# A change to a kernel

A Trainium2 kernel in raw Bass. Each change is traced through the code before it is run; then its result is given, and at the end why.

## The inputs

The reference program's inputs, by name, type and shape:

~~~text
x: float32 [32, 64, 256]
ctx_2048: float32 [32, 64, 256]
mask_BxS2_bf1: bool [32, 64]
L0_xattn_ln1_w: float32 [256]
L0_xattn_ln1_b: float32 [256]
L0_xattn_q_w: float32 [256, 256]
L0_xattn_q_b: float32 [256]
L0_xattn_k_w: float32 [256, 256]
L0_xattn_k_b: float32 [256]
L0_xattn_v_w: float32 [256, 256]
L0_xattn_v_b: float32 [256]
L0_xattn_cproj_w: float32 [256, 256]
L0_xattn_cproj_b: float32 [256]
L0_xattn_ln2_w: float32 [256]
L0_xattn_ln2_b: float32 [256]
L0_xattn_fc_w: float32 [256, 1024]
L0_xattn_fc_b: float32 [1024]
L0_xattn_proj_w: float32 [1024, 256]
L0_xattn_proj_b: float32 [256]
~~~

## The kernel

This version passes the check below. Parts that the changes do not touch are left out, as marked.

~~~python
from contextlib import ExitStack
import numpy as np
import concourse.bass as bass
from concourse import mybir
F32 = mybir.dt.float32
F32R = mybir.dt.float32r
BF16 = mybir.dt.bfloat16
U8 = mybir.dt.uint8
ALU = mybir.AluOpType
ACT = mybir.ActivationFunctionType
AX = mybir.AxisListType
P = 128
B, S, D, H = 32, 64, 256, 16
HD = D // H
INNER = 4 * D
N = B * S
KC = D // P
MB = INNER // P
GT = 256
TT = GT // P
G = N // GT
BG = GT // S
HP = H // 2
EPS = 1e-5
SCALE = 1.0 / float(np.sqrt(np.float32(HD)))
MASKED = -(2.0 ** 100)
PARTS = 3
N_PARTS = 2
Q_SLOTS = (0, 0, 0, 1, 1, 2)
K_SLOTS = (0, 1, 2, 0, 1, 0)
MASK_ROW = HD * len(Q_SLOTS)
SCORE_ROWS = MASK_ROW + 1
SHIFT_ROWS = SCORE_ROWS + N_PARTS
SLOTS = len(Q_SLOTS)
LOADS = SLOTS + 1
FC_CHUNKS = MB // 2
PAIR_OF_ONES = float(np.array([0x3F803F80], np.uint32).view(np.float32)[0])
COLS = {"ln1_w": 0, "ln1_b": 2, "q_b": 4, "k_b": 6, "v_b": 8, "ln2_w": 10, "ln2_b": 12, "fc_b": 14}
N_COLS = 14 + MB
class Group:
    def __init__(self, j, c):
        self.j, self.c = j, c
        self.slot = c % 2
    def count(self, per_group, k=0):
        const = per_group * self.c + k
        if isinstance(self.j, int):
            return 2 * per_group * self.j + const
        return self.j * (2 * per_group) + const
    def loads(self, per_load, before=0):
        const = per_load * (self.c // 2 + 1 - before)
        if isinstance(self.j, int):
            return per_load * self.j + const
        return self.j * per_load + const
    def start(self):
        return self.count(GT)
def wait(eng, sem, value):
    if isinstance(value, int) and value <= 0:
        return
    eng.wait_ge(sem, value)
def build(nc, x, ctx_t, mask, cols, cproj_b, proj_b, q_w, k_w, v_w, cproj_w, fc_w, proj_w, out):
# ... lines 61 to 64 left out
    with ExitStack() as stack:
        def sb(name, shape, dt=F32):
            return stack.enter_context(nc.sbuf_tensor(name, shape, dt))
        def psum(name, shape, dt=F32):
            return stack.enter_context(nc.psum_tensor(name, shape, dt))
        def sem(name):
            return stack.enter_context(nc.semaphore(name))
# ... lines 72 to 139 left out
        bank0 = psum("bank0", [P, 2, 256])
        bank1 = psum("bank1", [P, 2, 256])
        scores = psum("scores", [P, 2, 512])
        bank4 = psum("bank4", [P, 2, 256])
        bank5 = psum("bank5", [P, 2, 256])
        bank6 = psum("bank6", [P, 2, 256])
        bank7 = psum("bank7", [P, 2, KC, P])
        n_turn_ps = bank4[:, 0, 0:KC * P]
        n_t_ps = bank4[0:N_PARTS * H // KC, 0, 0:KC * P]
        w_loaded = {n: sem(f"w_loaded_{n}") for n in ("q", "k", "v", "c", "fc", "proj")}
        col_loaded = sem("col_loaded")
        cb_loaded = sem("cb_loaded")
# ... lines 152 to 167 left out
        vb_repeated = sem("vb_repeated")
        w_high = {n: sem(f"w_high_{n}") for n in ("q", "k", "v", "c", "fc", "proj")}
        w_split = {n: sem(f"w_split_{n}") for n in ("q", "k", "v", "c", "fc", "proj")}
        bias_summed = sem("bias_summed")
        bias_ready = sem("bias_ready")
# ... lines 173 to 190 left out
        z_high = sem("z_high")
        n_kept = sem("n_kept")
        exped = sem("exped")
        o_high = sem("o_high")
# ... lines 195 to 198 left out
        n_split = sem("n_split")
        hid_made = sem("hid_made")
        st2_made = sem("st2_made")
        mv2_made = sem("mv2_made")
# ... lines 203 to 207 left out
        z_made = sem("z_made")
        k_left = sem("k_left")
        q_left = sem("q_left")
        recip_made = sem("recip_made")
        o_made = sem("o_made")
        z_split = sem("z_split")
        z2_split = sem("z2_split")
        g_high = sem("g_high")
        g_split = sem("g_split")
# ... lines 217 to 226 left out
        def ctx_parts(a):
            return (z2_hi, z2_lo) if a.c == 1 else (ctx_hi, ctx_lo)
        def in_tiles(ap):
            return ap.rearrange("p (t w) -> p t w", t=TT)
        def k_bank(a):
            return bank4 if a.c == 1 else bank0
        def q_bank(a):
            return bank5 if a.c == 1 else bank1
        def hid_bank(g, p):
            return bank5[:, p, :] if g.c == 0 else (bank1, bank5)[p][:, 0, :]
        def first_full(c):
            return c.c == 0
        def late(g):
            return isinstance(g.j, int) and g.count(1) >= G - 2
        def is_last(g):
            return late(g) and g.count(1) == G - 1
        def weigh_bank(g, p):
            if g.c == 0 and p:
                return bank4.rearrange("p w (k t) -> p w k t", k=KC)
            return bank7
        def fc_bank(g, m):
            return (bank5, bank6)[m % 2] if late(g) else (bank4, bank5)[m % 2]
        def mlp_out(g, t):
            if is_last(g) and t:
                return bank7[:, 0, :, :].rearrange("p k t -> p (k t)")
            return (bank4 if late(g) else bank6)[:, t, :]
        def run_steps(eng, first_step, second_step, full_step, last_attention, last_mlp):
            first_step(Group(0, 0))
# ... lines 255 to 261 left out
        def _(sp):
            def stack_mask(g):
                sp.dma_start(k_stack[g.slot][MASK_ROW:MASK_ROW + 1].rearrange("r h t m w -> r h (t m w)"),
                             mask_rows[g.c:g.c + 1].rearrange("r t m w -> r (t m w)").unsqueeze(1)
                             .broadcast_to([1, H // KC, KC * GT])) \
                  .then_inc(stacked[g.slot], 16)
# ... lines 268 to 281 left out
            def first_step(a):
                load_ctx(Group(0, 2))
                load_w("fc", fc_raw, fc_w)
                sp.wait_ge(mask_ready, 1)
                sp.wait_ge(stacks_set[0], 16)
# ... lines 287 to 297 left out
            def store(c):
                sp.wait_ge(y_made, c.count(1, 1))
                sp.dma_start(out_rows[:, bass.ds(c.count(TT), TT), :], y[c.slot][:]).then_inc(stored[c.slot], 16)
            def full_step(a, b, c, ahead=True):
                if ahead:
                    load_x(Group(a.j, a.c + 1))
                    load_ctx(Group(a.j, a.c + 1))
                sp.wait_ge(shifted, a.count(4, -4))
                stack_mask(a)
                stack_parts(a)
                store(c)
            def load_x(g):
                wait(sp, z_made, g.count(1, -2))
                wait(sp, xb_made, g.count(1, -2))
                sp.dma_start(x_in[g.c % 3][:], x_rows[:, bass.ds(g.count(TT), TT), :]).then_inc(x_loaded[g.c % 3], 16)
            def load_ctx(g):
                wait(sp, ctx_split, g.count(1, -1))
                sp.dma_start(ctx_in[g.slot][:],
                             ctx_v[:, :, bass.ds(g.start(), GT)]).then_inc(ctx_loaded[g.slot], 16)
            def load_w(name, dst, w):
                sp.dma_start(dst[:], w.rearrange("(k p) n -> p k n", p=P)).then_inc(w_loaded[name], 16)
            def load_row(dst, v, loaded):
                sp.dma_start(dst[:], v.rearrange("(a n) -> a n", a=1).broadcast_to([P, D])).then_inc(loaded, 16)
# ... lines 321 to 341 left out
        def _(pool):
            gp = nc.gpsimd
            gp.memset(ident[:], 0.0).then_inc(idents_zeroed, 1)
            gp.memset(ident_b[:], 0.0).then_inc(idents_zeroed, 1)
            gp.memset(power[:], -0.5)
            gp.memset(one_rows[:], 1.0).then_inc(one_rows_set, 1)
            pool.wait_ge(idents_zeroed, 2)
            for t in (ident, ident_b):
                gp.affine_select(out=t[:], in_=t[:], compare_op=ALU.not_equal, fill=1.0, base=0,
                                 pattern=[[-1, P]], channel_multiplier=1).then_inc(idents_ready, 1)
            def rest_of_ctx(a):
                pool.wait_ge(ctx_loaded[a.slot], a.loads(16))
                pool.wait_ge(ctx_high, a.count(1, 1))
                gp.tensor_tensor(ctx_lo[:], ctx_in[a.slot][:], ctx_hi[:].bitcast(F32),
                                 ALU.subtract).then_inc(ctx_split, 1)
            def scale_1(a):
                pool.wait_ge(var1_made, a.count(1, 1))
                wait(pool, z_made, a.count(1))
                gp.tensor_tensor(rs1[:], ve1[:], power[:], ALU.pow).then_inc(rs1_made, 1)
            def x_and_bias(a):
                pool.wait_ge(x_loaded[a.c % 3], 16 * (a.c // 3 + 1))
                wait(pool, hid_made, a.count(2, -2))
                gp.tensor_tensor(xb[a.slot][:], x_in[a.c % 3][:],
                                 c_bias[:].unsqueeze(1).broadcast_to([P, TT, D]), ALU.add).then_inc(xb_made, 1)
            def rest_of_w(name):
                pool.wait_ge(w_high[name], 1)
                gp.tensor_tensor(w_lo[name][:], w_raw[name][:], w_hi[name][:].bitcast(F32),
                                 ALU.subtract).then_inc(w_split[name], 1)
            def third_k(a):
                third(a, "k", k_second, k_third)
            def third_q(a):
                third(a, "q", q_second, q_third)
            def first_step(a):
                for bd in v_bd:
                    gp.memset(bd[:], 0.0).then_inc(v_zeroed, 1)
                pool.wait_ge(idents_ready, 2)
                pool.wait_ge(v_zeroed, 2)
                scale_1(a)
                rest_of_w("v")
                scale_1(Group(0, 1))
                third_k(a)
                third_q(a)
                scale_1(Group(0, 2))
            def second_step(a, b):
                third_k(a)
                third_q(a)
                rest_of_ctx(Group(0, 2))
                rest_of_w("c")
                pool.wait_ge(bias_ready, 3)
                x_and_bias(b)
                third_k(Group(0, 2))
                third_q(Group(0, 2))
                rest_of_o(b, 0)
                rest_of_o(b, 1)
                row_scale(b, 0)
                x_and_bias(a)
                row_scale(b, 1)
                pool.wait_ge(w_high["proj"], 1)
                gp.tensor_tensor(proj_lo[:], proj_raw[:], proj_hi[:].bitcast(F32),
                                 ALU.subtract).then_inc(w_split["proj"], 1)
            def full_step(a, b, c, ahead=True):
                if not first_full(c):
                    third_k(a)
                    third_q(a)
                keep_hidden(c, 0)
                keep_hidden(c, 1)
                x_and_bias(a)
                if ahead:
                    scale_1(Group(a.j, a.c + 1))
                rest_of_o(b, 0)
                if ahead:
                    rest_of_ctx(Group(a.j, a.c + 1))
                rest_of_o(b, 1)
                row_scale(b, 0)
                row_scale(b, 1)
            def last_attention(b, c):
                pool.wait_ge(z2_made, c.count(2, 2))
                keep_hidden(c, 0)
                keep_hidden(c, 1)
                rest_of_o(b, 0)
                rest_of_o(b, 1)
                row_scale(b, 0)
                row_scale(b, 1)
            def last_mlp(c):
                pool.wait_ge(z2_made, c.count(2, 2))
                keep_hidden(c, 0)
                keep_hidden(c, 1)
            def third(g, n, second, made):
                pool.wait_ge(second, g.count(1, 1))
                wait(pool, stacked[g.slot], g.loads(16 * LOADS, before=1))
                gp.tensor_tensor(part[n, 2][g.slot][:], rest[n][:], part[n, 1][g.slot][:],
                                 ALU.subtract).then_inc(made, 1)
            def row_scale(g, p):
                pool.wait_ge(var2_made, g.count(2, p + 1))
                gp.tensor_tensor(rs2[:, p:p + 1], ve2[:, p:p + 1], power[:, 0:1], ALU.pow).then_inc(rs2_made, 1)
            def keep_hidden(g, p):
                pool.wait_ge(hid_made, g.count(2, p + 1))
                if p == 0:
                    wait(pool, y_made, g.count(1, -1))
                pool.wait_ge(pb_loaded, 16)
                gp.tensor_tensor(hb[g.slot][:, p, :], hid[:, p, :], pb_rows[:], ALU.add).then_inc(hb_made, 1)
            def rest_of_o(g, p):
                pool.wait_ge(o_high, g.count(2, p + 1))
                wait(pool, projected, g.count(2, p))
                gp.tensor_tensor(o_lo[:], o[:], o_hi[:].bitcast(F32), ALU.subtract).then_inc(o_split, 1)
            run_steps(pool, first_step, second_step, full_step, last_attention, last_mlp)
        @block.scalar
        def _(act):
            sc = nc.scalar
            def fetch_table(func):
                sc.activation(table_scratch[:], one_rows[0:1, 0:1], func)
            def lead(g, n, made, bank, bias, first):
                act.wait_ge(made, g.count(1, 1))
                wait(act, stacked[g.slot], g.loads(16 * LOADS, before=1))
                for m in range(KC):
# ... lines 457 to 459 left out
            def second(g, n, left, made):
                act.wait_ge(left, g.count(1, 1))
                sc.copy(part[n, 1][g.slot][:], rest[n][:]).then_inc(made, 1)
            def keep_maxima(g, p):
                act.wait_ge(n_turned, g.count(2, p + 1))
                wait(act, n_stacked[p], g.count(16))
                sc.copy(n_t[p][:], n_t_ps).then_inc(n_kept, 1)
            def stack_maxima(g, p):
                act.wait_ge(n_kept, g.count(2, p + 1))
                act.dma_start(q_stack[g.slot][SCORE_ROWS:SHIFT_ROWS, :, p, :, :]
                              .rearrange("r h m w -> r h (m w)"), n_t[p][:]) \
                   .then_inc(n_stacked[p], 16)
            def exp(g, p):
                wait(act, weighed, g.count(2, p - 1))
                for s in range(2):
                    act.wait_ge(shifted, g.count(4, 2 * p + s + 1))
                    sc.activation(probs[p][:, 4 * s:4 * s + 4, :, :],
                                  scores[:, s, :].rearrange("p (h b q) -> p h b q", h=4, b=2),
                                  ACT.Exp, scale=SCALE).then_inc(exped, 1)
            def o_lead(g, p):
                act.wait_ge(o_made, g.count(2, p + 1))
                wait(act, projected, g.count(2, p))
                sc.copy(o_hi[:], o[:]).then_inc(o_high, 1)
# ... lines 483 to 488 left out
            def high(dst, src, count):
                sc.copy(dst[:], src[:]).then_inc(count, 1)
            def high_of_ctx(a):
                act.wait_ge(ctx_loaded[a.slot], a.loads(16))
                if a.c > 1:
                    act.wait_ge(v_made, 1 if a.c == 2 else a.c)
                high(ctx_parts(a)[0], ctx_in[a.slot], ctx_high)
            def high_of_z2(c):
                act.wait_ge(z2_turned, c.count(1, 1))
                if first_full(c):
                    act.wait_ge(v_made, 2)
                wait(act, fc_made, c.count(4))
                high(z2_hi, bank0, z2_high)
            def keep_v(a, zeroed=False):
                act.wait_ge(v_made, a.count(1, 1))
                if zeroed:
                    act.wait_ge(v_zeroed, 2)
                wait(act, weighed, a.count(2, -2))
                for b in range(2):
                    for par in range(2):
                        last = sc.copy(
                            v_bd[a.slot][S * par:S * par + S, :, :, par, :]
                            .rearrange("p (t b) h d -> p t b h d", b=2)[:, :, b, :, :],
                            bank6[S * b:S * b + S, :, :].rearrange("p t (h w d) -> p t h w d", w=2,
                                                                   d=HD)[:, :, :, par, :])
                last.then_inc(v_kept, 1)
            def high_of_z(a):
                act.wait_ge(z_turned, a.count(1, 1))
                wait(act, q_made, a.count(1))
                high(z_hi, q_bank(a), z_high)
            def lead_k(a):
                lead(a, "k", k_made, k_bank(a), col[:, COLS["k_b"]:COLS["k_b"] + KC], k_lead)
            def lead_q(a):
                lead(a, "q", q_made, q_bank(a), q_bias, q_lead)
            def second_k(a):
                second(a, "k", k_left, k_second)
            def second_q(a):
                second(a, "q", q_left, q_second)
            def set_stack(s):
                act.dma_start(stack_kq[s][MASK_ROW:SHIFT_ROWS].rearrange("r h s t m w -> r (h s) (t m w)"),
                              one_rows[:].unsqueeze(1).broadcast_to([SHIFT_ROWS - MASK_ROW, H, KC * GT])) \
                   .then_inc(stacks_set[s], 16)
            def scaled_high(name, dst, src, scale):
                for k in range(KC):
                    last = sc.activation(dst[:, k, :], src[:, k, :], ACT.Copy,
                                         scale=col[:, COLS[scale] + k:COLS[scale] + k + 1])
                last.then_inc(w_high[name], 1)
            def first_step(a):
                act.dma_start(ctx_in[0][:], ctx_v[:, :, 0:GT]).then_inc(ctx_loaded[0], 16)
                act.dma_start(w_raw["k"][:], k_w.rearrange("(k p) n -> p k n", p=P)).then_inc(w_loaded["k"], 16)
                act.wait_ge(one_rows_set, 1)
                fetch_table(ACT.Exp)
                for s in range(2):
                    set_stack(s)
                high_of_ctx(a)
                act.wait_ge(w_loaded["k"], 16)
                high(w_hi["k"], w_raw["k"], w_high["k"])
                act.wait_ge(w_loaded["q"], 16)
                act.wait_ge(col_loaded, 16)
                scaled_high("q", w_hi["q"], w_raw["q"], "ln1_w")
                high_of_z(a)
                act.wait_ge(w_loaded["v"], 16)
                high(w_hi["v"], w_raw["v"], w_high["v"])
                high_of_ctx(Group(0, 1))
                lead_k(a)
                act.wait_ge(bias_ready, 1)
                lead_q(a)
                second_k(a)
                second_q(a)
                high_of_z(Group(0, 1))
                keep_v(a, zeroed=True)
            def second_step(a, b):
                lead_k(a)
                lead_q(a)
                second_k(a)
                second_q(a)
                high_of_ctx(Group(0, 2))
                act.wait_ge(w_loaded["fc"], 16)
                for k in range(KC):
                    sc.activation(fc_hi[:, k, :], fc_raw[:, k, :], ACT.Copy,
                                  scale=col[:, COLS["ln2_w"] + k:COLS["ln2_w"] + k + 1]).then_inc(w_high["fc"], 1)
                keep_v(a, zeroed=True)
                keep_maxima(b, 0)
                stack_maxima(b, 0)
                high_of_z(Group(0, 2))
                keep_maxima(b, 1)
                stack_maxima(b, 1)
                act.wait_ge(w_loaded["c"], 16)
                high(w_hi["c"], w_raw["c"], w_high["c"])
                lead_k(Group(0, 2))
                exp(b, 0)
                lead_q(Group(0, 2))
                exp(b, 1)
                second_k(Group(0, 2))
                second_q(Group(0, 2))
                o_lead(b, 0)
                keep_maxima(a, 0)
                stack_maxima(a, 0)
                o_lead(b, 1)
                act.wait_ge(w_loaded["proj"], 16)
                high(proj_hi, proj_raw, w_high["proj"])
            def full_step(a, b, c, ahead=True):
                fetch_table(ACT.Exp)
                if not first_full(c):
                    lead_k(a)
                keep_maxima(b, 1)
                stack_maxima(b, 1)
                if not first_full(c):
                    lead_q(a)
                exp(b, 0)
                if not first_full(c):
                    second_k(a)
                high_of_z2(c)
                if not first_full(c):
                    second_q(a)
                exp(b, 1)
                fetch_table(ACT.Gelu_apprx_tanh)
                if first_full(c):
                    act.wait_ge(bias_ready, 2)
                chunk(c, 0)
                keep_v(a)
                o_lead(b, 0)
                chunk(c, 1)
                if ahead:
                    high_of_ctx(Group(a.j, a.c + 1))
                chunk(c, 2)
                o_lead(b, 1)
                chunk(c, 3)
                keep_maxima(a, 0)
                stack_maxima(a, 0)
                if ahead:
                    high_of_z(Group(a.j, a.c + 1))
            def last_attention(b, c):
                fetch_table(ACT.Exp)
                keep_maxima(b, 1)
                stack_maxima(b, 1)
                exp(b, 0)
                high_of_z2(c)
                exp(b, 1)
                fetch_table(ACT.Gelu_apprx_tanh)
                chunk(c, 0)
                o_lead(b, 0)
                chunk(c, 1)
                chunk(c, 2)
                o_lead(b, 1)
                chunk(c, 3)
            def last_mlp(c):
                high_of_z2(c)
                for m in range(FC_CHUNKS):
                    chunk(c, m)
            run_steps(act, first_step, second_step, full_step, last_attention, last_mlp)
        @block.vector
        def _(dve):
            ve = nc.vector
            def rest_of_w(name):
                dve.wait_ge(w_high[name], 1)
                ve.tensor_tensor(w_lo[name][:], w_raw[name][:], w_hi[name][:].bitcast(F32),
                                 ALU.subtract).then_inc(w_split[name], 1)
            def rest_of_scaled(name, lo, raw, hi, scale):
                dve.wait_ge(w_high[name], 1)
                for k in range(KC):
                    last = ve.scalar_tensor_tensor(lo[:, k, :], raw[:, k, :],
                                                   col[:, COLS[scale] + k:COLS[scale] + k + 1],
                                                   hi[:, k, :].bitcast(F32), ALU.mult, ALU.subtract)
                last.then_inc(w_split[name], 1)
            def carry_wait():
                ve.memset(wait_carrier[:], 0.0)
            def maxima(g, p):
                dve.wait_ge(scored, g.count(2, p + 1))
                ve.reduce_max(mx[p][:], scores[:, :, :].rearrange("p s (h k) -> p (s h) k", k=S),
                              AX.X).then_inc(maxed, 1)
                dve.wait_ge(maxed, g.count(2, p + 1))
                wait(dve, n_turned, g.count(2, p - 1))
                lead, rest = [n_parts[p][:, :, k, :] for k in range(N_PARTS)]
                m = mx[p][:].rearrange("p (w i) -> p w i", w=2)
                ve.tensor_scalar(lead, m, -1.0, None, ALU.mult).then_inc(n_lead, 1)
                dve.wait_ge(n_lead, g.count(2, p + 1))
                ve.scalar_tensor_tensor(rest, m, -1.0, lead, ALU.mult, ALU.subtract).then_inc(n_split, 1)
            def hidden(g, p):
                dve.wait_ge(projected, g.count(2, p + 1))
                dve.wait_ge(xb_made, g.count(1, 1))
                wait(dve, hb_made, g.count(2, p - 1))
                ve.tensor_tensor(hid[:, p, :], hid_bank(g, p), xb[g.slot][:, p, :], ALU.add).then_inc(hid_made, 1)
                dve.wait_ge(hid_made, g.count(2, p + 1))
                ve.bn_stats(st2[:, p, :], hid[:, p, :]).then_inc(st2_made, 1)
            def variance2(g, p):
                dve.wait_ge(st2_made, g.count(2, p + 1))
                carry_wait()
                ve.bn_aggr(mv2[:, p, :], st2[:, p, :]).then_inc(mv2_made, 1)
                dve.wait_ge(mv2_made, g.count(2, p + 1))
                ve.tensor_scalar(ve2[:, p:p + 1], mv2[:, p, 1:2], EPS, None, ALU.add).then_inc(var2_made, 1)
            def normal2(g, p):
                dve.wait_ge(rs2_made, g.count(2, p + 1))
                wait(dve, z2_turned, g.count(1))
                ve.tensor_scalar(z2[:, p, :], hid[:, p, :], mv2[:, p, 0:1], rs2[:, p:p + 1],
                                 ALU.subtract, ALU.mult).then_inc(z2_made, 1)
# ... lines 685 to 691 left out
            def outputs(g, p):
                dve.wait_ge(weighed, g.count(2, p + 1))
                wait(dve, o_made, g.count(2, p))
                ve.reciprocal(recip[:], weigh_bank(g, p)[:, 1, :, :]).then_inc(recip_made, 1)
                dve.wait_ge(recip_made, g.count(2, p + 1))
                wait(dve, o_split, g.count(2, p))
                ve.tensor_tensor(o[:], weigh_bank(g, p)[:, 0, :, :], recip[:], ALU.mult).then_inc(o_made, 1)
            def output(c):
                dve.wait_ge(mlp_made, c.count(1, 1))
                dve.wait_ge(hb_made, c.count(2, 2))
                wait(dve, stored[c.slot], c.loads(16, before=1))
                bank = bank4 if late(c) else bank6
                ve.tensor_tensor(y[c.slot][:], bank[:], hb[c.slot][:], ALU.add).then_inc(y_made, 1)
            def parts_of(g, m):
# ... lines 706 to 711 left out
            def stats1(a):
                dve.wait_ge(x_loaded[a.c % 3], 16 * (a.c // 3 + 1))
                for t in range(TT):
                    last = ve.bn_stats(st1[:, t, :], x_in[a.c % 3][:, t, :])
                last.then_inc(st1_made, 1)
# ... lines 717 to 724 left out
            def normal1(a):
# ... lines 726 to 730 left out
                last.then_inc(z_made, 1)
            def left_k(a):
                left(a, "k", k_lead, k_bank(a), col[:, COLS["k_b"]:COLS["k_b"] + KC], k_third, k_left)
            def left_q(a):
                left(a, "q", q_lead, q_bank(a), q_bias, q_third, q_left)
            def rest_of_z(a):
                dve.wait_ge(z_high, a.count(1, 1))
                wait(dve, q_made, a.count(1))
                ve.tensor_tensor(z_lo[:], q_bank(a)[:], z_hi[:].bitcast(F32), ALU.subtract).then_inc(z_split, 1)
            def rest_of_ctx(a):
                hi, lo = ctx_parts(a)
                dve.wait_ge(ctx_high, a.count(1, 1))
                ve.tensor_tensor(lo[:], ctx_in[a.slot][:], hi[:].bitcast(F32), ALU.subtract).then_inc(ctx_split, 1)
            def rest_of_z2(c):
                dve.wait_ge(z2_high, c.count(1, 1))
                wait(dve, fc_made, c.count(4))
                ve.tensor_tensor(z2_lo[:], bank0[:], z2_hi[:].bitcast(F32), ALU.subtract).then_inc(z2_split, 1)
            def rest_of_fc(k):
                dve.wait_ge(w_high["fc"], k + 1)
                ve.scalar_tensor_tensor(fc_lo[:, k, :], fc_raw[:, k, :],
                                        col[:, COLS["ln2_w"] + k:COLS["ln2_w"] + k + 1],
                                        fc_hi[:, k, :].bitcast(F32), ALU.mult, ALU.subtract).then_inc(w_split["fc"], 1)
            def first_step(a):
                for n in n_wide:
                    ve.memset(n[:], 0.0).then_inc(n_wide_zeroed, 1)
                dve.wait_ge(n_wide_zeroed, TT)
                ve.memset(ones_bd[:], 0.0).then_inc(ones_zeroed, 1)
                dve.wait_ge(ones_zeroed, 1)
                for w in range(2):
                    ve.memset(ones_bd[S * w:S * w + S, w, :], 1.0).then_inc(ones_ready, 1)
                stats1(a)
                variance1(a)
                rest_of_ctx(a)
                normal1(a)
                rest_of_w("k")
                rest_of_scaled("q", w_lo["q"], w_raw["q"], w_hi["q"], "ln1_w")
                rest_of_z(a)
                dve.wait_ge(bias_summed, 1)
                ve.tensor_tensor(q_bias[:], bank7[:, 0, 0, 0:KC], col[:, COLS["q_b"]:COLS["q_b"] + KC],
                                 ALU.add).then_inc(bias_ready, 1)
                stats1(Group(0, 1))
                variance1(Group(0, 1))
                dve.wait_ge(mask_loaded, 16)
                ve.tensor_scalar(mask_rows[:], mask_u8[:].rearrange("g (t w) -> g t w", t=TT).unsqueeze(2)
                                 .broadcast_to([G, TT, KC, P]), 1.0, -MASKED, ALU.subtract,
                                 ALU.mult).then_inc(mask_ready, 1)
                left_k(a)
                normal1(Group(0, 1))
                rest_of_ctx(Group(0, 1))
                left_q(a)
                ve.tensor_copy(vb_rep[:], col[:, COLS["v_b"]:COLS["v_b"] + KC].unsqueeze(2)
                               .broadcast_to([P, KC, P])).then_inc(vb_repeated, 1)
                rest_of_z(Group(0, 1))
            def second_step(a, b):
                stats1(Group(0, 2))
                variance1(Group(0, 2))
                left_k(a)
                left_q(a)
                normal1(Group(0, 2))
                rest_of_fc(0)
                maxima(b, 0)
                rest_of_fc(1)
                maxima(b, 1)
                rest_of_z(Group(0, 2))
                left_k(Group(0, 2))
                dve.wait_ge(bias_summed, 2)
                ve.tensor_tensor(fc_bias[:], bank7[:, 1, 0, 0:MB], col[:, COLS["fc_b"]:COLS["fc_b"] + MB],
                                 ALU.add).then_inc(bias_ready, 1)
                dve.wait_ge(cb_loaded, 16)
                ve.tensor_tensor(c_bias[:], bank7[:, 0, :, :].rearrange("p k t -> p (k t)"), cb_rows[:],
                                 ALU.add).then_inc(bias_ready, 1)
                left_q(Group(0, 2))
                outputs(b, 0)
                outputs(b, 1)
                hidden(b, 0)
                variance2(b, 0)
                maxima(a, 0)
                hidden(b, 1)
                variance2(b, 1)
                maxima(a, 1)
            def full_step(a, b, c, ahead=True):
                normal2(c, 0)
                if not first_full(c):
                    left_k(a)
                normal2(c, 1)
                if not first_full(c):
                    left_q(a)
                rest_of_z2(c)
                if ahead:
                    stats1(Group(a.j, a.c + 1))
                    variance1(Group(a.j, a.c + 1))
                outputs(b, 0)
                parts_of(c, 0)
                if ahead:
                    normal1(Group(a.j, a.c + 1))
                outputs(b, 1)
                parts_of(c, 1)
                maxima(a, 0)
                parts_of(c, 2)
                hidden(b, 0)
                variance2(b, 0)
                parts_of(c, 3)
                maxima(a, 1)
                if ahead:
                    rest_of_z(Group(a.j, a.c + 1))
                hidden(b, 1)
                variance2(b, 1)
                if not ahead:
                    normal2(b, 0)
                    normal2(b, 1)
                output(c)
            def last_attention(b, c):
                rest_of_z2(c)
                outputs(b, 0)
                parts_of(c, 0)
                outputs(b, 1)
                parts_of(c, 1)
                hidden(b, 0)
                variance2(b, 0)
                hidden(b, 1)
                variance2(b, 1)
                parts_of(c, 2)
                normal2(b, 0)
                normal2(b, 1)
                parts_of(c, 3)
            def last_mlp(c):
                rest_of_z2(c)
                output(Group(0, c.c - 1))
                for m in range(FC_CHUNKS):
                    parts_of(c, m)
                dve.wait_ge(stored[c.slot], c.loads(16, before=1))
                for t in range(TT):
                    dve.wait_ge(mlp_made, c.count(1, 1 + t))
                    dve.wait_ge(hb_made, c.count(2, 1 + t))
                    ve.tensor_tensor(y[c.slot][:, t, :], mlp_out(c, t), hb[c.slot][:, t, :],
                                     ALU.add).then_inc(y_made, 1)
            run_steps(dve, first_step, second_step, full_step, last_attention, last_mlp)
        @block.tensor
        def _(pe):
            mm = nc.tensor.matmul
            def three_pass(out_ap, a_hi, a_lo, b_hi, b_lo, first, last):
                mm(out_ap, a_hi, b_hi, start=first, stop=False, skip_group_check=True)
                mm(out_ap, a_lo, b_hi, start=False, stop=False, skip_group_check=True)
                return mm(out_ap, a_hi, b_lo, start=False, stop=last, skip_group_check=True)
# ... lines 875 to 886 left out
            def score(g, p):
                if p == 0:
                    wait(pe, exped, g.count(4))
                else:
                    pe.wait_ge(maxed, g.count(2, 1))
                q, k = q_stack[g.slot], k_stack[g.slot]
                for h in range(H):
                    for b in range(2):
                        rows = slice(S * b, S * b + S)
                        last = mm(scores[S * b:S * b + S, h // 8, S * (h % 8):S * (h % 8) + S],
                                  q[0:SCORE_ROWS, h % 8, p, h // 8, rows], k[0:SCORE_ROWS, h % 8, p, h // 8, rows],
                                  start=True, stop=True,
                                  skip_group_check=True)
                last.then_inc(scored, 1)
            def turn_maxima(g, p):
                pe.wait_ge(n_split, g.count(2, p + 1))
                if g.c == 1 and p == 0:
                    pe.wait_ge(o_made, 2)
                if p:
                    pe.wait_ge(n_kept, g.count(2, 1))
                for m in range(KC):
                    first = N_PARTS * H // KC * m
                    last = mm(n_turn_ps[:, P * m:P * m + P], n_wide[p][:, first:first + P], ident_b[:],
                              start=(m == 0), stop=True, skip_group_check=True)
                last.then_inc(n_turned, 1)
            def shift(g, p):
                q, k = q_stack[g.slot], k_stack[g.slot]
                pe.wait_ge(n_stacked[p], g.count(16, 16))
                if p == 0:
                    pe.wait_ge(maxed, g.count(2, 2))
                else:
                    pe.wait_ge(exped, g.count(4, 2))
                for s in range(2):
                    for i in range(4):
                        for b in range(2):
                            rows = slice(S * b, S * b + S)
                            for par in range(2):
                                h = 2 * (4 * s + i) + par
                                last = mm(scores[S * par:S * par + S, s, P * i + S * b:P * i + S * b + S],
                                          k[0:SHIFT_ROWS, h % 8, p, h // 8, rows],
                                          q[0:SHIFT_ROWS, h % 8, p, h // 8, rows],
                                          start=True, stop=True,
                                          skip_group_check=True)
                    last.then_inc(shifted, 1)
            def weigh(g, p):
                pe.wait_ge(exped, g.count(4, 2 * p + 2))
                if g.c == 0:
                    pe.wait_ge(n_kept, 2)
                else:
                    pe.wait_ge(o_made, g.count(2, p))
                for i in range(4):
                    mm(weigh_bank(g, p)[32 * i:32 * i + 32, 1, :, :], ones_bd[:].rearrange("p w d -> p (w d)"),
                       probs[p][:, i:HP:4, :, :].rearrange("p h b q -> p h (b q)"),
                       start=True, stop=True, skip_group_check=True)
                for half in range(KC):
                    for b in range(2):
                        for i in range(4):
                            hp = 4 * half + i
                            last = mm(weigh_bank(g, p)[32 * i:32 * i + 32, 0, half, S * b:S * b + S],
                                      v_bd[g.slot][:, 2 * p + b, hp, :, :].rearrange("p w d -> p (w d)"),
                                      probs[p][:, hp, b, :], start=True, stop=True, skip_group_check=True)
                last.then_inc(weighed, 1)
            def project(g, p, g_next):
                pe.wait_ge(o_split, g.count(2, p + 1))
                if g.c == 0:
                    pe.wait_ge(q_left, 2)
                    wait(pe, hid_made, p)
                elif p == 0 and g_next is not None:
                    pe.wait_ge(q_left, g_next.count(1, 1))
                for k in range(KC):
                    last = three_pass(hid_bank(g, p), o_hi[:, k, :], o_lo[:, k, :], w_hi["c"][:, k, :],
                                      w_lo["c"][:, k, :], k == 0, k == KC - 1)
                last.then_inc(projected, 1)
            def fc_chunk(g, m):
                bank = fc_bank(g, m)
                for h in range(2):
                    cols_m = slice(P * (2 * m + h), P * (2 * m + h) + P)
                    for k in range(KC):
                        last = three_pass(bank[:, h, :], fc_hi[:, k, cols_m], fc_lo[:, k, cols_m],
                                          z2_hi[:, k, :], z2_lo[:, k, :], h == 0 and k == 0, k == KC - 1)
                last.then_inc(fc_made, 1)
            def make_k(a):
                pe.wait_ge(ctx_split, a.count(1, 1))
                wait(pe, z2_split, a.count(1, -2))
                if a.c == 2:
                    pe.wait_ge(k_left, 1)
                by_feature(k_bank(a), "k", *ctx_parts(a)).then_inc(k_made, 1)
            def make_v(a, t):
                if t == 0:
                    if 0 < a.c < 3:
                        pe.wait_ge(v_kept, a.count(1))
                    wait(pe, y_made, a.count(1, -2))
                rows = slice(P * t, P * t + P)
                hi, lo = ctx_parts(a)
                for k in range(KC):
                    last = three_pass(bank6[:, t, :], hi[:, k, rows], lo[:, k, rows],
                                      w_hi["v"][:, k, :], w_lo["v"][:, k, :], t == 0 and k == 0, k == KC - 1)
                if t == TT - 1:
                    last.then_inc(v_made, 1)
            def turn_z(a):
                pe.wait_ge(z_made, a.count(1, 1))
                if a.c == 2:
                    pe.wait_ge(q_left, 1)
                elif a.c > 2:
                    pe.wait_ge(hid_made, a.count(2, -3))
                turn(q_bank(a), z).then_inc(z_turned, 1)
            def turn_z2(c):
                pe.wait_ge(z2_made, c.count(2, 2))
                turn(bank0, z2).then_inc(z2_turned, 1)
            def make_q(a):
                pe.wait_ge(z_split, a.count(1, 1))
                by_feature(q_bank(a), "q", z_hi, z_lo).then_inc(q_made, 1)
            def column_sums(out_cols, w_name_raw, vec, blocks):
                for m in blocks:
                    for k in range(KC):
                        last = mm(out_cols[:, m:m + 1], w_name_raw[:, k, P * m:P * m + P],
                                  col[:, COLS[vec] + k:COLS[vec] + k + 1],
                                  start=(m == 0 and k == 0), stop=(k == KC - 1), skip_group_check=True)
                return last
            def keep_clock(out_ap, n):
                for _ in range(n):
                    mm(out_ap, ident_b[:], ident_b[:], start=True, stop=True, skip_group_check=True)
            def first_step(a):
                pe.wait_ge(idents_ready, 2)
                keep_clock(scores[:, 0, 0:P], 48)
                turn_z(a)
                keep_clock(scores[:, 0, 0:P], 4)
                pe.wait_ge(w_split["k"], 1)
                make_k(a)
                pe.wait_ge(col_loaded, 16)
                pe.wait_ge(w_loaded["q"], 16)
                column_sums(bank7[:, 0, 0, 0:KC], w_raw["q"], "ln1_b", range(KC)).then_inc(bias_summed, 1)
                pe.wait_ge(w_split["q"], 1)
                make_q(a)
                pe.wait_ge(w_split["v"], 1)
                make_v(a, 0)
                make_v(a, 1)
            def first_score(g):
                pe.wait_ge(stacked[g.slot], g.loads(16 * LOADS))
                score(g, 0)
            def mlp(g, m, t):
                rows = slice(P * t, P * t + P)
                for k in (2 * m, 2 * m + 1):
                    last = three_pass(mlp_out(g, t), g_hi[:, k, rows], g_lo[:, k, rows],
                                      proj_hi[:, k, :], proj_lo[:, k, :],
                                      k == 0 and (t == 0 or is_last(g)), k == MB - 1)
                return last
            def mlp_chunks(c, chunks):
                for m in chunks:
                    pe.wait_ge(g_split, c.count(4, m + 1))
                    for t in range(TT):
                        last = mlp(c, m, t)
                return last
            def second_step(a, b):
                turn_z(a)
                make_k(a)
                make_q(a)
                make_v(a, 0)
                make_v(a, 1)
                pe.wait_ge(stacks_set[0], 16)
                first_score(b)
                turn_z(Group(0, 2))
                make_k(Group(0, 2))
                pe.wait_ge(k_left, 2)
                turn_maxima(b, 0)
                score(b, 1)
                pe.wait_ge(w_loaded["c"], 16)
                pe.wait_ge(vb_repeated, 1)
                pe.wait_ge(bias_ready, 1)
                for k in range(KC):
                    mm(bank7[:, 0, :, :].rearrange("p k t -> p (k t)"), vb_rep[:, k, :], w_raw["c"][:, k, :],
                       start=(k == 0), stop=(k == KC - 1), skip_group_check=True)
                pe.wait_ge(w_loaded["fc"], 16)
                column_sums(bank7[:, 1, 0, 0:MB], fc_raw, "ln2_b", range(MB // 2))
                turn_maxima(b, 1)
                column_sums(bank7[:, 1, 0, 0:MB], fc_raw, "ln2_b", range(MB // 2, MB)).then_inc(bias_summed, 1)
                pe.wait_ge(q_left, 2)
                make_q(Group(0, 2))
                keep_clock(bank5[:, 0, 0:P], 10)
                shift(b, 0)
                pe.wait_ge(v_kept, 1)
                pe.wait_ge(ones_ready, 2)
                pe.wait_ge(bias_ready, 3)
                shift(b, 1)
                weigh(b, 0)
                keep_clock(bank5[:, 0, 0:P], 10)
                weigh(b, 1)
                pe.wait_ge(stacks_set[1], 16)
                first_score(a)
                make_v(Group(0, 2), 0)
                pe.wait_ge(w_split["c"], 1)
                project(b, 0, a)
                turn_maxima(a, 0)
                score(a, 1)
                project(b, 1, a)
                make_v(Group(0, 2), 1)
                pe.wait_ge(q_left, 3)
                keep_clock(bank1[:, 0, 0:P], 24)
            def full_step(a, b, c, ahead=True):
                if not first_full(c):
                    make_k(a)
                turn_maxima(b, 1)
                if not first_full(c):
                    make_q(a)
                shift(b, 0)
                if not first_full(c):
                    make_v(a, 0)
                else:
                    keep_clock(bank1[:, 0, 0:P], 24)
                pe.wait_ge(k_left, a.count(1, 1))
                turn_z2(c)
                if not first_full(c):
                    make_v(a, 1)
                shift(b, 1)
                weigh(b, 0)
                pe.wait_ge(z2_split, c.count(1, 1))
                if first_full(c):
                    pe.wait_ge(w_split["fc"], KC)
                fc_chunk(c, 0)
                pe.wait_ge(hid_made, c.count(2, 2))
                fc_chunk(c, 1)
                pe.wait_ge(gelued, c.count(4, 1))
                fc_chunk(c, 2)
                weigh(b, 1)
                pe.wait_ge(gelued, c.count(4, 2))
                fc_chunk(c, 3)
                project(b, 0, a)
                pe.wait_ge(v_kept, a.count(1, 1))
                if first_full(c):
                    pe.wait_ge(w_split["proj"], 1)
                mlp_chunks(c, (0,))
                first_score(a)
                mlp_chunks(c, (1,))
                pe.wait_ge(gelued, c.count(4, 4))
                project(b, 1, a)
                turn_maxima(a, 0)
                score(a, 1)
                mlp_chunks(c, (2,))
                if ahead:
                    turn_z(Group(a.j, a.c + 1))
                mlp_chunks(c, (3,)).then_inc(mlp_made, 1)
            def last_attention(b, c):
                turn_maxima(b, 1)
                shift(b, 0)
                keep_clock(bank7[:, 0, 0, :], 20)
                turn_z2(c)
                weigh(b, 0)
                shift(b, 1)
                pe.wait_ge(z2_split, c.count(1, 1))
                fc_chunk(c, 0)
                pe.wait_ge(y_made, c.count(1))
                fc_chunk(c, 1)
                weigh(b, 1)
                pe.wait_ge(gelued, c.count(4, 1))
                fc_chunk(c, 2)
                pe.wait_ge(gelued, c.count(4, 2))
                fc_chunk(c, 3)
                project(b, 0, None)
                mlp_chunks(c, (0,))
                pe.wait_ge(gelued, c.count(4, 3))
                project(b, 1, None)
                mlp_chunks(c, (1, 2))
                turn_z2(b)
                mlp_chunks(c, (3,)).then_inc(mlp_made, 1)
            def last_mlp(c):
                pe.wait_ge(z2_split, c.count(1, 1))
                for m in range(FC_CHUNKS):
                    if m >= 2:
                        pe.wait_ge(gelued, c.count(4, m - 1))
                    fc_chunk(c, m)
                pe.wait_ge(y_made, c.count(1))
                for t in range(TT):
# ... lines 1159 to 1163 left out
_INS = ("x", "ctx_t", "mask", "cols", "cproj_b", "proj_b", "q_w", "k_w", "v_w", "cproj_w", "fc_w", "proj_w")
def kernel(**inputs):
    import concourse.bacc as bacc
    from concourse.bass_utils import run_bass_kernel_spmd
    def by_partition(name):
        return np.asarray(inputs["L0_xattn_" + name]).reshape(-1, P).T
    def head_minor(w):
        halves = w.reshape(*w.shape[:-1], KC, P // HD, HD)
        return np.swapaxes(halves, -1, -2).reshape(w.shape)
# ... lines 1173 to 1185 left out
    args = [nc.dram_tensor(f"in_{n}", a.shape, mybir.dt.from_np(a.dtype), kind="ExternalInput").ap()
            for n, a in arrays.items()]
    out = nc.dram_tensor("out", (N, D), F32, kind="ExternalOutput").ap()
# ... lines 1189 to 1192 left out
~~~

## The check

Each version is built for the chip and then run in the instruction-level simulator with its race detector on. The run must end, and the outputs must be finite and agree with the reference within bounds. A version can fail by a data race, a semaphore race, a deadlock, NaN or inf, wrong values, a read of memory that it has not written, or a refusal by the build. The simulator fills memory that was never written with NaN and refuses most reads of bytes that still belong to an earlier tile.

## Change 1, to the kernel above

~~~diff
--- before.py
+++ after.py
@@ -390,7 +390,6 @@
                 pool.wait_ge(bias_ready, 3)
                 x_and_bias(b)
                 third_k(Group(0, 2))
-                third_q(Group(0, 2))
                 rest_of_o(b, 0)
                 rest_of_o(b, 1)
                 row_scale(b, 0)
@@ -402,7 +401,7 @@
             def full_step(a, b, c, ahead=True):
                 if not first_full(c):
                     third_k(a)
-                    third_q(a)
+                third_q(a)
                 keep_hidden(c, 0)
                 keep_hidden(c, 1)
                 x_and_bias(a)
@@ -570,26 +569,27 @@
                 keep_v(a, zeroed=True)
                 keep_maxima(b, 0)
                 stack_maxima(b, 0)
+                lead_k(Group(0, 2))
                 high_of_z(Group(0, 2))
                 keep_maxima(b, 1)
                 stack_maxima(b, 1)
                 act.wait_ge(w_loaded["c"], 16)
                 high(w_hi["c"], w_raw["c"], w_high["c"])
-                lead_k(Group(0, 2))
+                second_k(Group(0, 2))
                 exp(b, 0)
+                exp(b, 1)
                 lead_q(Group(0, 2))
-                exp(b, 1)
-                second_k(Group(0, 2))
-                second_q(Group(0, 2))
                 o_lead(b, 0)
+                o_lead(b, 1)
                 keep_maxima(a, 0)
                 stack_maxima(a, 0)
-                o_lead(b, 1)
                 act.wait_ge(w_loaded["proj"], 16)
                 high(proj_hi, proj_raw, w_high["proj"])
             def full_step(a, b, c, ahead=True):
                 fetch_table(ACT.Exp)
-                if not first_full(c):
+                if first_full(c):
+                    high_of_z2(c)
+                else:
                     lead_k(a)
                 keep_maxima(b, 1)
                 stack_maxima(b, 1)
@@ -598,9 +598,8 @@
                 exp(b, 0)
                 if not first_full(c):
                     second_k(a)
-                high_of_z2(c)
-                if not first_full(c):
-                    second_q(a)
+                    high_of_z2(c)
+                second_q(a)
                 exp(b, 1)
                 fetch_table(ACT.Gelu_apprx_tanh)
                 if first_full(c):
@@ -791,30 +790,29 @@
                 maxima(b, 0)
                 rest_of_fc(1)
                 maxima(b, 1)
+                left_k(Group(0, 2))
                 rest_of_z(Group(0, 2))
-                left_k(Group(0, 2))
                 dve.wait_ge(bias_summed, 2)
                 ve.tensor_tensor(fc_bias[:], bank7[:, 1, 0, 0:MB], col[:, COLS["fc_b"]:COLS["fc_b"] + MB],
                                  ALU.add).then_inc(bias_ready, 1)
                 dve.wait_ge(cb_loaded, 16)
                 ve.tensor_tensor(c_bias[:], bank7[:, 0, :, :].rearrange("p k t -> p (k t)"), cb_rows[:],
                                  ALU.add).then_inc(bias_ready, 1)
-                left_q(Group(0, 2))
                 outputs(b, 0)
                 outputs(b, 1)
                 hidden(b, 0)
                 variance2(b, 0)
-                maxima(a, 0)
                 hidden(b, 1)
                 variance2(b, 1)
-                maxima(a, 1)
+                maxima(a, 0)
             def full_step(a, b, c, ahead=True):
                 normal2(c, 0)
                 if not first_full(c):
                     left_k(a)
                 normal2(c, 1)
-                if not first_full(c):
-                    left_q(a)
+                if first_full(c):
+                    maxima(b, 1)
+                left_q(a)
                 rest_of_z2(c)
                 if ahead:
                     stats1(Group(a.j, a.c + 1))
@@ -1060,10 +1058,9 @@
                 column_sums(bank7[:, 1, 0, 0:MB], fc_raw, "ln2_b", range(MB // 2))
                 turn_maxima(b, 1)
                 column_sums(bank7[:, 1, 0, 0:MB], fc_raw, "ln2_b", range(MB // 2, MB)).then_inc(bias_summed, 1)
+                shift(b, 0)
                 pe.wait_ge(q_left, 2)
                 make_q(Group(0, 2))
-                keep_clock(bank5[:, 0, 0:P], 10)
-                shift(b, 0)
                 pe.wait_ge(v_kept, 1)
                 pe.wait_ge(ones_ready, 2)
                 pe.wait_ge(bias_ready, 3)
@@ -1076,35 +1073,39 @@
                 make_v(Group(0, 2), 0)
                 pe.wait_ge(w_split["c"], 1)
                 project(b, 0, a)
+                make_v(Group(0, 2), 1)
+                project(b, 1, a)
                 turn_maxima(a, 0)
                 score(a, 1)
-                project(b, 1, a)
-                make_v(Group(0, 2), 1)
-                pe.wait_ge(q_left, 3)
-                keep_clock(bank1[:, 0, 0:P], 24)
+                keep_clock(bank7[:, 0, 0, :], 14)
             def full_step(a, b, c, ahead=True):
-                if not first_full(c):
+                if first_full(c):
+                    pe.wait_ge(k_left, a.count(1, 1))
+                    turn_z2(c)
+                    turn_maxima(b, 1)
+                    pe.wait_ge(z2_split, c.count(1, 1))
+                    pe.wait_ge(w_split["fc"], KC)
+                    fc_chunk(c, 0)
+                    shift(b, 0)
+                    pe.wait_ge(hid_made, c.count(2, 2))
+                    fc_chunk(c, 1)
+                    shift(b, 1)
+                    weigh(b, 0)
+                else:
                     make_k(a)
-                turn_maxima(b, 1)
-                if not first_full(c):
+                    turn_maxima(b, 1)
                     make_q(a)
-                shift(b, 0)
-                if not first_full(c):
+                    shift(b, 0)
                     make_v(a, 0)
-                else:
-                    keep_clock(bank1[:, 0, 0:P], 24)
-                pe.wait_ge(k_left, a.count(1, 1))
-                turn_z2(c)
-                if not first_full(c):
+                    pe.wait_ge(k_left, a.count(1, 1))
+                    turn_z2(c)
                     make_v(a, 1)
-                shift(b, 1)
-                weigh(b, 0)
-                pe.wait_ge(z2_split, c.count(1, 1))
-                if first_full(c):
-                    pe.wait_ge(w_split["fc"], KC)
-                fc_chunk(c, 0)
-                pe.wait_ge(hid_made, c.count(2, 2))
-                fc_chunk(c, 1)
+                    shift(b, 1)
+                    weigh(b, 0)
+                    pe.wait_ge(z2_split, c.count(1, 1))
+                    fc_chunk(c, 0)
+                    pe.wait_ge(hid_made, c.count(2, 2))
+                    fc_chunk(c, 1)
                 pe.wait_ge(gelued, c.count(4, 1))
                 fc_chunk(c, 2)
                 weigh(b, 1)
~~~

### Trace

1. The diff, hunk by hunk.
 - Pool `second_step`: `third_q(Group(0, 2))` leaves. In `full_step`, `third_q(a)` becomes unconditional.
 - ACT `second_step`: `lead_k(Group(0, 2))` moves before `high_of_z`, and `second_k` before `exp(b, 0)`. `lead_q` moves after `exp(b, 1)`, both `o_lead` calls come before `keep_maxima(a, 0)`, and `second_q` leaves.
 - ACT `full_step`: on the first full step `high_of_z2(c)` comes before `keep_maxima(b, 1)`. `second_q(a)` is unconditional.
 - DVE: `left_k(2)` precedes `rest_of_z(2)`. `left_q(2)` and `maxima(a, 1)` move into the first full step.
 - PE `second_step`: `shift(b, 0)` precedes the `q_left` wait and `make_q`. One bank5 clock is dropped. `make_v(2, 1)` and `project(b, 1)` precede `turn_maxima(a, 0)`. The bank1 clock and its `q_left` 3 wait go, and a clock on bank7 appears.
 - PE `full_step`: the first-full branch becomes turn_z2, turn_maxima(b,1), fc_chunk 0, shift 0, fc_chunk 1, shift 1, weigh 0.

2. Names. In `second_step`, b = Group(0,0) and a = Group(0,1). In the first `full_step`, c = Group(0,0), b = Group(0,1), a = Group(0,2). The removed `maxima(a, 1)` and the added `maxima(b, 1)` are therefore the same work, with `maxed`, `n_lead` and `n_split` reaching 4. The removed and added third_q, second_q and left_q all concern group 2, so each runs once.

3. Is `lead_k(2)` before `high_of_z(2)` a cycle? `lead` waits `k_made` 3 from `make_k(2)`, which PE issues after `turn_z(2)` and before `turn_maxima(b, 0)`. It also waits `stacked[0]` at `loads(112, before=1)` = 112, group 0's stack. `keep_maxima(b, 0)` precedes it on ACT and needs only `score(b, 0)`, which itself needs `stacked[0]` at 112. All of these are met without `z_high` 3.

4. Is `make_q(2)` reachable? It waits `z_split` 3 from DVE `rest_of_z(2)`, now behind `left_k(2)`, whose printed argument is `k_lead`. ACT gives `k_lead` 3 and then `z_high` 3 with no need of `q_made` 3 (`wait(act, q_made, a.count(1))` is 2). `shift(b, 0)` needs `n_stacked[0]` 16 and `maxed` 2, both available. The body of `left` is partly left out, but `third_k` for groups 0 and 1 precedes on Pool anyway.

5. Does `lead_q(2)` after `exp(b, 1)` block? `exp(b, 1)` needs `shifted` 4 from `shift(b, 1)`, which waits `bias_ready` 3 on DVE. DVE reaches those sums without `left_q(2)`. Then `lead_q` needs `q_made` 3, already issued before `shift(b, 1)`. No cycle.

6. Bank5 and bank1. `project(b, 0)` writes `bank5[:, 0]` after `q_left` 2, and `project(b, 1)` writes `bank5[:, 1]` after `hid_made` 1. `left_q(2)` reads bank1 later. The next writer of bank1 is `project` for Group(0,1), p = 0, behind `pe.wait_ge(q_left, g_next.count(1, 1))` = 3. The dropped bank1 clock was what needed the removed wait.

7. The new clock on `bank7[:, 0, 0, :]`. Earlier readers are the bias sums (`bias_ready` 3) and `outputs(Group(0,0), 0)`. The preceding `turn_maxima(a, 0)` executes `pe.wait_ge(o_made, 2)` because g.c == 1 and p == 0. Both readers are finished. The next use is `weigh(b, 0)` on the same PE queue.

8. `high_of_z2` early on ACT: it waits `z2_turned` 1 and `v_made` 2. PE issues `turn_z2(c)` first in the new branch, after `k_left` 3, so bank0's reader is done. `z2_turned` needs `z2_made` 2, from `normal2` on DVE, which needs `rs2_made` 2. Pool's `row_scale(b, 1)` precedes its wait on `w_high["proj"]`. No cycle.

9. `rest_of_z2(c)` on DVE follows `maxima(b, 1)` and `left_q(2)`. `maxima` needs `scored` 4 from `score(a, 1)` at the end of PE `second_step`, and `left_q` needs ACT's `lead_q(2)`. Both come earlier.

10. Bank4 in the new branch. `turn_maxima(b, 1)` waits `n_split` 4 and `n_kept` 3, then writes `n_turn_ps = bank4[:, 0, 0:KC * P]`, all 256 columns, and makes `n_turned` 4. ACT's `keep_maxima(b, 1)` waits for 4 and reads `n_t_ps = bank4[0:N_PARTS * H // KC, 0, 0:KC * P]`, partitions 0 to 15. It makes `n_kept` 4.
 PE next runs `fc_chunk(c, 0)`. `late(c)` is false: count 0 against G - 2 = 6. So `fc_bank` gives bank4 for m = 0, and the first matmul writes `bank[:, 0, :]` on all 128 partitions. These are the same bytes as the ACT read.

11. Does a wait between them cover the read? There are two: `z2_split` at 1 and `w_split["fc"]` at KC = 2.
 - `z2_split` comes from DVE `rest_of_z2(c)`, which waits `z2_high` 1 and `fc_made` at 0 (skipped).
 - `z2_high` comes from ACT `high_of_z2(c)`, which now stands before `keep_maxima(b, 1)` on ACT. Its completion says nothing about the later read.
 - Ahead of it on DVE, `maxima(b, 1)` waits `n_turned` only at count(2, 0) = 2, and `left_q(2)` depends on a lead issued in `second_step`.
 - `w_split["fc"]` came from DVE's `rest_of_fc` in `second_step`.
 None implies `n_kept` 4.

12. In the earlier order, `shift(b, 1)` with `pe.wait_ge(n_stacked[p], g.count(16, 16))` = 32 for p = 1 stood before `fc_chunk(c, 0)`. That count needs the DMA behind `stack_maxima(b, 1)`, which waits `n_kept` 4. The same `shift(b, 1)` now stands after fc_chunks 0 and 1, and the `shift(b, 0)` after chunk 0 waits only `n_stacked[0]`. The TensorE write and the ScalarE read of bank4, quadrant 0, are unordered. The Trainium skill's PSUM page says two engines on one bank and quadrant at once raise a collision and give wrong data, and the engines run independently unless a semaphore orders them.

13. Could omitted lines close it? `fc_chunk`, `turn_maxima`, `keep_maxima`, `high_of_z2` and `rest_of_z2` are fully printed. `left` is partly left out, yet `left_q(2)` precedes `rest_of_z2`. A wait there on `n_kept` 4 would have no place in its printed arguments.

14. Remaining places. `fc_chunk(c, 1)` on bank5 keeps `hid_made` 2, after both hidden reads. `exp(b, 0)` needs `shift(b, 0)`, which PE reaches after `z2_split`, a count independent of exp. `second_q(2)` and then Pool's `third_q(2)` follow. The body of `chunk` is not printed, and nothing visible makes a cycle before the bank4 hazard.

15. Weighing: no deadlock appears on the printed paths. The missing order between `keep_maxima(Group(0,1), 1)` and `fc_chunk(Group(0,0), 0)` on bank4 exists on every schedule. Corrupted maxima would be only its consequence. The forecast is a data race in the first full step.

Verdict before the run: it fails with a data race (chance of passing: 6 in 100).

### Result

The version failed with a data race.

~~~text
PsumBankConflict: PSUM bank conflict (core 0): PE WRITE(bank4) and the earlier Activation READ(bank4) both use PSUM bank 4, partitions 0-31, and nothing orders them: the earlier instruction is Activation instruction #59 and engine PE is only synchronized with Activation instructions through #58.
Prior Instruction I-606 : ACT TensorCopy wait:S[n_stacked1]>=16 out=[dt.bfloat16@n_t1_set:[[256, 16], [1, 256]]] in=[dt.float32@bank4_set:[[512, 16], [1, 256]]]  update:S[n_kept]++1
Current Instruction I-2431 :  PE Matmult wait:S[w_split_fc]>=2 out=[dt.float32@bank4_set:[[512, 128], [1, 256]]] in=[dt.float32r@z2_hi_set:[[512, 128], [1, 256]], dt.float32r@fc_hi_set:[[2048, 128], [1, 128]]] start_tensor_calc=True stop_tensor_calc=False tile_size=(128, 128) tile_position=(0, 0) 
~~~

## Trying a fix

Steps 10 to 12 found this: I-606 is the `keep_maxima(b, 1)` read of bank4, I-2431 the first matmul of `fc_chunk(c, 0)`, waiting only `w_split_fc` 2. PE knows Activation through #58, not #59. The repair must supply `n_kept` 4 before that chunk.

~~~diff
--- before.py
+++ after.py
@@ -1084,4 +1084,5 @@
                     turn_z2(c)
                     turn_maxima(b, 1)
+                    pe.wait_ge(n_kept, b.count(2, 2))
                     pe.wait_ge(z2_split, c.count(1, 1))
                     pe.wait_ge(w_split["fc"], KC)
~~~

With b = Group(0, 1) the wait is for 2 + 2 = 4, the count that the bank4 copy itself raises. It needs `n_turned` 4, which PE issues just before, and `high_of_z2(c)`, fed by the still earlier `turn_z2(c)`, so no cycle forms. The fifth increment follows a later turn on PE. The main risk is a second fault hidden behind the first, perhaps in a left-out body; the printed bank and stack uses appear ordered. Chance of passing: 87 in 100.

The patched version passed the check.

The run confirms that `n_kept` at 4 orders the pair in the simulator; the patched version was not run on a chip. The patch cures the fault with one wait and keeps each part of the change, giving up only an overlap of `fc_chunk(c, 0)` with the copy.

## Why change 1 failed

The deciding rule is in the Trainium skill's PSUM page: two engines on one bank and quadrant need an ordering semaphore. Before the change, besides `n_stacked[1]`, the `exped` wait at 6 and `z2_split` implied the copy, since `exp(b, 0)` and `high_of_z2(c)` followed it on ACT. A chip could be harmed by collision or wrong read data on overlap, or by lost maxima if the write came first (not run).

The trace in hindsight. The trace's forecast was right and by the real cause. Steps 10 to 12 decided it. Step 3 is false where it says that `keep_maxima(b, 0)` "needs only `score(b, 0)`": it waits for `n_turned` 1 from `turn_maxima(b, 0)`, which also stands behind `k_left` 2 and `n_split` 1; its finding of no cycle still holds. Step 12 is false where it says that `shift(b, 0)` "waits only `n_stacked[0]`": it also waits for `maxed` 4, which does not imply the copy either. Step 12 also names only one of the three waits that ordered the pair before the change.

Steps 4, 13 and 14 touch the left-out bodies of `left` and `chunk`; the message confirms step 13, that nothing there orders the pair. The pass of the patched version settles that the order examined in steps 3 to 9 ends without deadlock in the simulator, and no second fault showed.

To carry over. When work is moved past a wait, or past an increment that a wait counts, list what that wait implied for each PSUM bank. Here `n_stacked[1]` at 32, `exped` at 6 and `z2_split` at 1 each ordered the ACT read of bank4 before its next matmul, and the change removed all three orders: the first two by moving the chunk ahead of `shift(b, 1)` on PE, the third by moving `high_of_z2(c)` ahead of the copy on ACT.
